# A change to a kernel

A Trainium2 kernel in raw Bass. Each change is traced through the code before it is run; then its result is given, and at the end why.

## The inputs

From the reference program:

~~~python
kernel_name = 'mk_adaln_d1_jaxref_r8_5e3a0b'
~~~

The reference program's inputs, by name, type and shape:

~~~text
L0_attn_x: float32 [4, 1024, 128]
L0_attn_W_q: float32 [128, 128]
L0_attn_W_k: float32 [128, 128]
L0_attn_W_v: float32 [128, 128]
L0_attn_W_o: float32 [128, 128]
L0_ffn_sg: float32 [352, 128]
L0_ffn_su: float32 [352, 128]
L0_ffn_sd: float32 [128, 352]
L0_ffn_rg: float32 [7, 352, 128]
L0_ffn_ru: float32 [7, 352, 128]
L0_ffn_rd: float32 [7, 128, 352]
L0_ffn_wr: float32 [7, 128]
L0_ffn_rb: float32 [7]
L0_c: float32 [4, 128]
L0_wmod: float32 [128, 768]
~~~

## The kernel

This version passes the check below. Parts that the changes do not touch are left out, as marked.

~~~python
from contextlib import ExitStack
import numpy as np
import concourse.bass as bass
from concourse import mybir
F32 = mybir.dt.float32
BF16 = mybir.dt.bfloat16
I32 = mybir.dt.int32
F32R = mybir.dt.float32r
ALU = mybir.AluOpType
ACT = mybir.ActivationFunctionType
AX = mybir.AxisListType
B, S, D = 4, 1024, 128
NH, DK = 16, 8
HQ = 4
NG = NH // HQ
NQ = B * NG
T = 128
TB = S // T
NT = B * TB
CH = 512
NP = 3
RUNS = ((0, NP), (0, 2), (0, 1))
KR = sum(b - a for a, b in RUNS) * DK
HG = 64
KS = HG - NP
HC = HQ // 2
VW = 32
NE, NI = 7, 352
EX = NE + 1
IC = [(0, 128), (128, 128), (256, 96)]
EPS = 1e-5
SCALE = float(DK) ** -0.5
LOW = -3.0e38
CG = CH // T
DW = CH // 2
KW = S + DW
TOP = 2
GRP = 2
GB = B // GRP
GT = NT // GRP
GC = GB * S // CH
NC = GRP * GC
STG = (TOP * GB * S + NE * (T - 1)) // T
ST = GRP * STG
RW = D + 2 * NE
SB = 4
SU = 3 * SB
CST, _at = {}, 0
for _name, _w in (("before", T), ("ones", T), ("steps", GT), ("tiles", STG), ("token", NT), ("pad", RW), ("spare", ST)):
    CST[_name] = (_at, _w)
    _at += _w
CSTW = _at
def key_tile(c, k, at=None):
    q0 = max(0, k - CG * c) * T
    return c, k, q0, q0 if at is None else at
STEPS = [[key_tile(0, 0)], [key_tile(0, 2)], [key_tile(0, 1), key_tile(0, 3, 0)],
         [key_tile(1, 0)], [key_tile(1, 1)], [key_tile(1, 2)], [key_tile(1, 6)], [key_tile(1, 3)], [key_tile(1, 4)],
         [key_tile(1, 5), key_tile(1, 7, 0)]]
NS = len(STEPS)
FROM = [min(at for _, _, _, at in tiles) for tiles in STEPS]
UNTIL = [max(at + CH - q0 for _, _, q0, at in tiles) for tiles in STEPS]
CHUNK_END = [sum(tiles[0][0] <= c for tiles in STEPS) for c in range(S // CH)]
MASKED = [sum(k >= CG * c for tiles in STEPS[:s + 1] for c, k, _, _ in tiles) for s in range(NS)]
assert sorted(t[:2] for tiles in STEPS for t in tiles) == [(c, k) for c in range(S // CH) for k in range(CG * (c + 1))]
assert all(sum(CH - q0 for _, _, q0, _ in tiles) == UNTIL[s] - FROM[s] for s, tiles in enumerate(STEPS))
HEAD_BANKS = [
    [(0, 0, T, True), (2, 0, 3 * T, True)],
    [(1, 0, 2 * T, True), (5, CH, 2 * T, True)],
    [(3, 0, CH, True)],
    [(4, CH, T, True), (6, CH, 3 * T, True)],
    [(7, CH, CH, True)],
] + [[(q, 0, CH, False)] for q in range(CG, TB)]
assert TB == 2 * CG == 8 and sum(w for bank in HEAD_BANKS for _, _, w, _ in bank) == T * TB * (TB + 1) // 2
SLOTS = 3
RING = 3
PAIRED = ((7, 6), (7, 6))
SPARE_BANKS = [[(s, p) for s in range(NS) if STEPS[s][0][0] == 1 - j and FROM[s] >= DW for p in range(2)] for j in range(HC)]
DIFF_AT = {at: (2 - j, j, q) for j in range(2) for at, q in zip(SPARE_BANKS[j], PAIRED[j])}
def halves(rows):
    rows = sorted(rows, reverse=True)
    return [tuple(sorted(rows[k:k + 2])) for k in range(0, len(rows), 2)]
def whole_pieces(j, paired):
    masked = [("masked", 2 * j + g, tuple((q, k0, w) for q, k0, w, _ in bank))
              for bank in HEAD_BANKS if bank[0][3] for g in range(2)]
    return masked + [("plain", 2 * j + g, ((q, 0, CH),)) for q in range(CG, TB) if q not in paired for g in range(2)]
def left_pieces(j, paired):
    return [("left", 2 * j + g, rows) for rows in halves(paired) for g in range(2)]
def early_pieces(j, paired):
    inner, units, out = whole_pieces(j, paired), halves(paired), []
    for t, rows in enumerate(units):
        part = inner[len(inner) * t // len(units):len(inner) * (t + 1) // len(units)]
        out += [("diff", 2 * j + g, rows) for g in range(2)] + part[:2]
        out += [("left", 2 * j + g, rows) for g in range(2)] + part[2:]
    return out
def piece_cost(kind, what):
    return len(what) * (DW + 75) if kind == "left" else sum(w + 70 for _, _, w in what)
def quad_pieces(n):
    near = [(n + 1,) + x for x in left_pieces(0, PAIRED[0]) + whole_pieces(1, PAIRED[1]) + left_pieces(1, PAIRED[1])]
    far = [(n + 2,) + x for x in whole_pieces(0, PAIRED[0])]
    whole = sum(piece_cost(k, w) for _, k, _, w in near + far)
    near, far = near if n + 1 < NQ else [], far if n + 2 < NQ else []
    slots = [((x + 1) / (NS * SLOTS), x) for x in range(NS * SLOTS)]
    plan, at = [], 0
    for k, (group, kind, h, what) in enumerate(near + far):
        slot = next((x for end, x in slots if at < end * whole), NS * SLOTS - 1)
        if kind == "left" and h >= 2:
            slot = max(slot, (SPARE_BANKS[1][0][0] + 1) * SLOTS)
        if near and k == len(near) + min(1, len(far)):
            plan.append((slot, "shift", n + 1, None, None))
        plan.append((slot, kind, group, h, what))
        at += piece_cost(kind, what)
    if near and not far:
        plan.append((7 * SLOTS, "shift", n + 1, None, None))
    units = {NQ - 2: range(4), NQ - 1: range(4, 2 * (B - 1))}.get(n, ())
    if units:
        order = [("turn", units[0])]
        for u in units[1:]:
            order += [("turn", u), ("project", u - 1)]
        order.append(("project", units[-1]))
        first = 3 * SLOTS if n == NQ - 2 else 2
        plan += [(first + k * (NS * SLOTS - first - 2) // len(order), kind, n, None, u)
                 for k, (kind, u) in enumerate(order)]
    out = []
    for x in range(NS * SLOTS):
        if x == 4 * SLOTS and n:
            out.append((x, "norm", n - 1, None, 1))
        if x == 7 * SLOTS:
            out.append((x, "norm", n, None, 0))
        out += [e for e in plan if e[0] == x]
    return out
def first_pieces():
    out = [(None, kind, 0, h, what) for j in range(HC) for kind, h, what in early_pieces(j, range(CG, TB))]
    out.append((None, "shift", 0, None, None))
    early = early_pieces(0, PAIRED[0])
    return out + [(None, kind, 1, h, what) for kind, h, what in early if kind != "left"]
RING_PIECES, RING_AT = [], {}
for _n, _pieces in [("first", first_pieces())] + [(n, quad_pieces(n)) for n in range(NQ)] + [("last", [(None, "norm", NQ - 1, None, 1)])]:
    RING_AT[_n] = range(len(RING_PIECES), len(RING_PIECES) + len(_pieces))
    RING_PIECES += _pieces
RING_INDEX = {e[1:]: x for x, e in enumerate(RING_PIECES)}
BY_ACT = {kind: [x for x, e in enumerate(RING_PIECES) if e[1] == kind] for kind in ("shift", "diff")}
BY_DVE = [x for x, e in enumerate(RING_PIECES) if e[1] not in BY_ACT]
TAKEN = {x: t for which in (BY_DVE, *BY_ACT.values()) for t, x in enumerate(which)}
LEFT_OF = {(e[2], e[3], q): x for x, e in enumerate(RING_PIECES) if e[1] == "left" for q in e[4]}
ABOVE = [[(RING_PIECES[x][2], RING_PIECES[x][3], q) for q in RING_PIECES[x][4]] for x in BY_ACT["diff"]]
ABOVE += [[(n + ahead, 2 * j + g, q) for g in range(2)] for n in range(NQ) for _, (ahead, j, q) in sorted(DIFF_AT.items()) if n + ahead < NQ]
ABOVE_AT = {key: t for t, keys in enumerate(ABOVE) for key in keys}
SHIFT_STEP = {RING_PIECES[x][2]: RING_PIECES[x][0] // SLOTS for x in BY_ACT["shift"] if RING_PIECES[x][0] is not None}
LAST_MAX = {n: max(x for x, e in enumerate(RING_PIECES) if e[2] == n and e[3] is not None) for n in range(NQ)}
FIRST_MAX = {n: min(x for x, e in enumerate(RING_PIECES) if e[2] == n and e[3] is not None) for n in range(NQ)}
def adaln_block(nc, x_d, wq_d, wk_d, wv_d, wo_d, sw_g_d, sw_u_d, sw_d_d, wr_d, rb_d, c_d, wmod_d,
                cos_d, sin_d, eye_d, tri_d, cst_d, ones_d, out_d):
    qs_d = nc.dram_tensor("q_parts_scratch", [NQ, NP, DK * HQ, S], BF16, kind="Internal").ap()
    ks_d = nc.dram_tensor("k_parts_scratch", [NQ, NP, DK * HQ, KW], BF16, kind="Internal").ap()
    slot_d = nc.dram_tensor("slot_rows_scratch", [ST * T, RW], F32, kind="Internal").ap()
    y_d = nc.dram_tensor("routed_results_scratch", [TOP * B * S + ST * T, D], F32, kind="Internal").ap()
    ctx = ExitStack()
    with ctx:
        def sb(name, shape, dt=F32, at=None):
            return (at or ctx).enter_context(nc.sbuf_tensor(name, shape, dt))
        def sem(name):
            return ctx.enter_context(nc.semaphore(name))
        xs = sb("xs", [T, NT, D])
        eye = sb("eye", [128, 128])
        wo = sb("wo", [D, D])
        gate_a = sb("gate_a", [128, B, D])
        wo_gated = sb("wo_gated", [D, B, D])
        gate_b = sb("gate_b", [128, B, D])
        mod2_rows = sb("mod2_rows", [128, 2, B, D])
        cst = sb("cst", [128, CSTW])
        mod1 = sb("mod1", [D, 2, B])
        mod2 = sb("mod2", [D, 2, B])
        y_in = [None, None]
        before_y = ExitStack()
        xn = sb("xn", [T, NT, D], at=before_y)
        before_y.close()
        h2_lo = sb("h2_lo", [D, NT * T], F32R, at=before_y)
        before_y.close()
        y_in[1] = sb("y_second", [T, NT, D])
        o_quads = xn[:].rearrange("p t d -> p (t d)").rearrange("p (k n e) -> p k n e", k=TB, n=NQ)
        o_rows = xn[:].rearrange("p t d -> p (t d)").rearrange("p (k b d) -> p k b d", k=TB, b=B)
        stats = sb("stats", [T, NT, 6])
        mean = sb("mean", [T, NT])
        part_a = sb("part_a", [T, NT])
        part_b = sb("part_b", [T, NT])
        rstd = sb("rstd", [T, NT])
        rb = sb("rb", [128, NE])
        nbias = sb("nbias", [T, NT])
        oT = sb("oT", [D, 2, CH])
        wr = sb("wr", [D, NE])
        hT = sb("hT", [D, 2, CH])
        att = ExitStack()
        v_all = sb("v_all", [T, NQ, TB, HQ * DK], at=att)
        qa, ka = [None] * 3, [None] * 3
        for m in (1, 2, 0):
            qa[m] = sb(f"qa{m}", [128, HC * S], BF16, at=att)
            ka[m] = sb(f"ka{m}", [128, HC * KW], BF16, at=att)
        above = sb("above", [T, HQ, TB - CG, DW], at=att)
        kd = sb("kd", [128, 2, DW], at=att)
        sb("spare", [T, 12 * CH - T - HQ * (TB - CG) * DW - 2 * DW - 3 * HC * DW // 2], at=att)
        v4 = [sb(f"v4_{m}", [T, TB, HQ, VW], at=att) for m in range(3)]
        tri = sb("tri", [T, CH], at=att)
        rowmax = [sb(f"rowmax{m}", [T, HQ, TB], at=att) for m in range(3)]
        leftmax = [sb(f"leftmax{m}", [T, HQ, TB - CG], at=att) for m in range(3)]
        mparts = [sb(f"mparts{m}", [HQ * TB, NP, T], BF16, at=att) for m in range(3)]
        mrest = sb("mrest", [HQ * TB, T], at=att)
        mneg = sb("mneg", [HQ * TB, T], at=att)
        junk = sb("junk", [T, RING, CH], at=att)
        outT = sb("outT", [128, 2, CH], at=att)
        recip = sb("recip", [T, CG, HQ], at=att)
        pre = ExitStack()
        wq = sb("wq", [D, 2, D], at=pre)
        wk = sb("wk", [D, 2, D], at=pre)
        wv = sb("wv", [D, D], at=pre)
        c_t = sb("c_t", [D, B], at=pre)
        c_s = sb("c_s", [D, B], at=pre)
        c_b = sb("c_b", [D, B, 128], at=pre)
        wmod = sb("wmod", [D, 6, D], at=pre)
        cos = sb("cos", [128, S], at=pre)
        sin = sb("sin", [128, S], at=pre)
        rot = sb("rot", [128, 2, 2, 2, CH], at=pre)
        qk_parts = sb("qk_parts", [128, 2, 2, NP, KW], BF16, at=pre)
        pre.close()
        probs = [sb(f"probs{m}", [T, HQ, CH], at=att) for m in range(4)]
        ws_hi = sb("ws_hi", [D, 2, NI], F32R, at=att)
        ws_lo = sb("ws_lo", [D, 2, NI], F32R, at=att)
        w_raw = sb("w_raw", [D, 2, 2, NI], at=att)
        wds = sb("wds", [128, len(IC), D], at=att)
        wds_gated = sb("wds_gated", [128, B, len(IC), D], at=att)
        gtmp = outT
        att.close()
        moe = ctx
        rows = sb("rows", [T, NT, RW], at=moe)
        h2_hi = sb("h2_hi", [D, NT * T], F32R, at=before_y)
        before_y.close()
        y_in[0] = sb("y_first", [T, NT, D], at=moe)
        w_hi = sb("w_hi", [D, NE, 2, NI], F32R, at=moe)
        w_lo = sb("w_lo", [D, NE, 2, NI], F32R, at=moe)
        wd = sb("wd", [128, NE, len(IC), D], at=moe)
        logit = sb("logit", [T, NT, NE], at=moe)
        prob = sb("prob", [T, NT, NE], at=moe)
        rank = sb("rank", [T, GT, NE], at=moe)
        chosen = sb("chosen", [T, GT, NE], at=moe)
        rsum = sb("rsum", [T, GT], at=moe)
        sel = sb("sel", [T, NT, NE], at=moe)
        pick = sb("pick", [T, GT, NE], at=moe)
        tot = sb("tot", [T, GT, NE], at=moe)
        scan = sb("scan", [T, 2, GT, NE], at=moe)
        reached = sb("reached", [T, NE, GT], at=moe)
        tcount = sb("tcount", [T, NE], at=moe)
        tend = sb("tend", [T, 2, NE], at=moe)
        tbase = sb("tbase", [T, NE], at=moe)
        passed = sb("passed", [1, STG, NE], at=moe)
        expert_f = sb("expert_f", [1, STG], at=moe)
        expert = sb("expert", [1, ST], I32, at=moe)
        slot_f = sb("slot_f", [T, TOP, GT], at=moe)
        slot = sb("slot", [T, TOP, NT], I32, at=moe)
        beats = sb("beats", [T, GT, NE, NE], at=moe)
        sg = sb("sg", [128, 2, NI], at=moe)
        srow = sb("srow", [T, SB, RW], at=moe)
        s_weight = sb("s_weight", [T, ST], at=moe)
        s_dest = sb("s_dest", [T, SU], I32, at=moe)
        shared_only = ExitStack()
        sgs = sb("sgs", [128, 3, CH], at=shared_only)
        hid = sb("hid", [128, 2, len(IC), CH], at=shared_only)
        shared_only.close()
        acc = sb("acc", [T, 2, CG, D], at=moe)
        h_hi = sb("h_hi", [D, 2, T], F32R, at=moe)
        h_lo = sb("h_lo", [D, 2, T], F32R, at=moe)
        hid_s = sb("hid_s", [T, 2, NI], at=moe)
        hidT = sb("hidT", [128, 2, len(IC), T], at=moe)
        y_s = sb("y_s", [T, SB, D], at=moe)
        ps = ctx.enter_context(nc.psum_tensor("ps", [128, 8, CH], F32))
        s_c = sem("s_c")
        s_wmod = sem("s_wmod")
        s_eye = sem("s_eye")
        s_wqkv = sem("s_wqkv")
        s_rope = sem("s_rope")
        s_ones = sem("s_ones")
        s_in = sem("s_in")
        s_x = [sem(f"s_x_row{b}") for b in range(B)]
        s_link = sem("s_link")
        s_glink = sem("s_glink")
        s_csilu = sem("s_csilu")
        s_mod1ps = sem("s_mod1ps")
        s_rstd = sem("s_rstd")
        s_vzero = sem("s_vzero")
        s_gsign = sem("s_gsign")
        s_gmag = sem("s_gmag")
        s_gates = sem("s_gates")
        s_cb = sem("s_cb")
        s_modps = sem("s_modps")
        s_mod = sem("s_mod")
        s_wo = sem("s_wo")
        s_raw = sem("s_raw")
        s_var = sem("s_var")
        s_std = sem("s_std")
        s_seen_act, s_seen_pool, s_seen_dve = sem("s_seen_act"), sem("s_seen_pool"), sem("s_seen_dve")
        s_xn = sem("s_xn")
        s_tp = sem("s_tp")
        s_hT = sem("s_hT")
        s_qk = sem("s_qk")
        s_prod = sem("s_prod")
        s_sum = sem("s_sum")
        s_hi = sem("s_hi")
        s_rest = sem("s_rest")
        s_mid = sem("s_mid")
        s_v = sem("s_v")
        s_v_free = sem("s_v_free")
        s_parts = sem("s_parts")
        s_spill = [sem(f"s_spill{m}") for m in range(2)]
        s_qk_in = [sem(f"s_qk_in{m}") for m in range(3)]
        s_ring = sem("s_ring")
        s_ring_free = sem("s_ring_free")
        s_shift_free = sem("s_shift_free")
        s_above = sem("s_above")
        s_kd = sem("s_kd")
        s_kd_hi = sem("s_kd_hi")
        s_kd_rest = sem("s_kd_rest")
        s_kd_mid = sem("s_kd_mid")
        s_kd_low = sem("s_kd_low")
        s_mrest = sem("s_mrest")
        s_mid_part = sem("s_mid_part")
        s_rowmax = sem("s_rowmax")
        s_mparts = sem("s_mparts")
        s_m_in = [sem(f"s_m_in{m}") for m in range(3)]
        s_scores = sem("s_scores")
        s_exp = sem("s_exp")
        s_mask = sem("s_mask")
        s_pv = sem("s_pv")
        s_outT = sem("s_outT")
        s_v4 = sem("s_v4")
        s_ot = sem("s_ot")
        s_oT = sem("s_oT")
        s_proj = sem("s_proj")
# ... lines 336 to 393 left out
        def quad(i, r):
            return 3 * i + r
        def third(i, r):
            return i + r // 3
        def ring_bank(x):
            return 5 + x % RING
        def ring_written(eng, x):
            eng.wait_ge(s_ring, x + 1)
        def ring_taken(eng, x):
            if x >= 0:
                eng.wait_ge({"shift": s_shift_free, "diff": s_above}.get(RING_PIECES[x][1], s_ring_free), TAKEN[x] + 1)
        def quads(eng, body):
            body(0, 0)
            for n in range(1, NQ):
                body((n - 1) // 3, (n - 1) % 3 + 1)
        def slot_steps(eng, first, last, body):
            for s in range(first, last + 1):
                body(0, s)
        def tile(i, r, lag):
            t = SU * i + (r - lag)
            if isinstance(t, int) and not 0 <= t < ST:
                return None
            return t, (r - lag) % SB, SU // SB * i + (r - lag) // SB
        FIRST_PART = (slice(0, TB), slice(TB, NT))
        TURN = (5, 6)
        GROUPED = 7
        PART = (slice(0, (B - 1) * TB), slice((B - 1) * TB, NT))
        GTILES = [slice(g * GT, (g + 1) * GT) for g in range(GRP)]
        def turned(n):
            return hT[:, n % 2, :] if n % 4 < 2 else oT[:, n % 2, :]
        def needs(eng, semaphore, value):
            if not (isinstance(value, int) and value <= 0):
                eng.wait_ge(semaphore, value)
        @block.sync
        def _(sp):
# ... lines 429 to 439 left out
            def spill(b):
                for p, cut in enumerate((s_hi, s_mid, s_parts)):
                    for w, scr in enumerate((qs_d, ks_d)):
                        sp.wait_ge(cut, (b * 2 + 1) * 2 + w + 1)
                        if w:
                            sp.wait_ge((s_kd_hi, s_kd_mid, s_kd_low)[p], b + 1)
                        at = NP - 1 - p if w else p
                        dst = scr[b * NG:(b + 1) * NG, at, :, :].rearrange("g r s -> r g s")
                        sp.dma_start(dst, qk_parts[:, b % 2, w, p, 0:KW if w else S]).then_inc(s_spill[b % 2], 16)
# ... lines 449 to 462 left out
            def load_shift(i, r):
                m = r % 3
                sp.wait_ge(s_mparts, quad(i, r) + 1)
                for g in range(2):
                    for p in range(NP):
                        row = g * HG + KS + p
                        sp.dma_start(qa[m][row:row + 1, :].rearrange("o (a t) -> o a t", t=T),
                                     mparts[m][g * HC * TB:(g + 1) * HC * TB, p, :]).then_inc(s_m_in[m], 16)
            UNIT = 16 * 2 * NP
# ... lines 472 to 497 left out
            def load_expert(e):
                if e == 0:
                    sp.wait_ge(s_ws_lo, 1)
                elif e >= 2:
                    sp.wait_ge(s_wlo, e - 1)
                sp.dma_start(w_raw[:, e % 2, 0, :], sw_g_d[1 + e, :, :]).then_inc(s_wraw[e % 2], 16)
                sp.dma_start(w_raw[:, e % 2, 1, :], sw_u_d[1 + e, :, :]).then_inc(s_wraw[e % 2], 16)
# ... lines 505 to 512 left out
            def load_rows(i, r):
                at = tile(i, r, -SB - 1)
                if at:
                    t, j, times = at
                    needs(sp, s_rowT, t - SB + 1)
                    needs(sp, s_meta, t - SB + 1)
                    sp.dma_start(srow[:, j, :], slot_d[bass.ds(t * T, T), :]).then_inc(s_srow[j], 16)
# ... lines 520 to 532 left out
            def read_results(g):
                for j in range(SB):
                    sp.wait_ge(s_y_out[j], 16 * ((STG * (g + 1) + SB - 1 - j) // SB))
                for n in range(g * GC, (g + 1) * GC):
                    for k in range(TOP):
                        sp.dma_start(y_in[k][:, n * CG:(n + 1) * CG, :], yv[k, :, n * CG:(n + 1) * CG, :]).then_inc(s_y_in[n], 16)
            def store(g):
                for n in range(g * GC, (g + 1) * GC):
                    sp.wait_ge(s_res, n + 1)
                    sp.dma_start(ov[:, n * CG:(n + 1) * CG, :], xs[:, n * CG:(n + 1) * CG, :]).then_inc(s_out, 16)
# ... lines 543 to 557 left out
            def values(i, r):
                m = r % 3
                nc.gpsimd.tensor_copy(v4[m][:, :, :, 0:DK],
                                      v_all[:, bass.ds(quad(i, r), 1), :, :].rearrange("p n k (h d) -> p (n k) h d", h=HQ)
                                      ).then_inc(s_v4, 1)
# ... lines 563 to 601 left out
            def shared_weights(n):
                if n == 0:
                    pool.wait_ge(s_ws_hi, 1)
                    nc.gpsimd.tensor_tensor(ws_lo[:], w_raw[:, 0, :, :], ws_hi[:].bitcast(F32), ALU.subtract).then_inc(s_ws_lo, 1)
                else:
                    c, (i0, w) = n - 1, IC[n - 1]
                    pool.wait_ge(s_wds, 16 * len(IC))
                    nc.gpsimd.tensor_tensor(wds_gated[0:w, :, c, :], wds[0:w, c:c + 1, :].to_broadcast((w, B, D)),
                                            gate_b[0:w, :, :], ALU.mult).then_inc(s_wds_gated, 1)
            def shift_parts(n):
                part = [mparts[n % 3][:, p, :] for p in range(NP)]
                pool.wait_ge(s_shift_free, n + 1)
                nc.gpsimd.tensor_tensor(mrest[:], mneg[:], part[0], ALU.subtract).then_inc(s_mrest, 1)
                pool.wait_ge(s_mrest, n + 1)
                nc.gpsimd.tensor_copy(part[1], mrest[:]).then_inc(s_mid_part, 1)
                pool.wait_ge(s_mid_part, n + 1)
                nc.gpsimd.tensor_tensor(part[2], mrest[:], part[1], ALU.subtract).then_inc(s_mparts, 1)
                pool.wait_ge(s_mparts, n + 1)
# ... lines 620 to 641 left out
            def scatter(k, t):
                nc.gpsimd.indirect_dma_start(slot_d, bass.IndirectOffsetOnAxis(ap=slot[:, k, t:t + 1], axis=0),
                                             rows[:, t, :], None).then_inc(s_scatter[t // GT], 16)
            def modulate_rows(n):
                b, ts = n * CG // TB, slice(n * CG, (n + 1) * CG)
                pool.wait_ge(s_tp2, n + 1)
                pool.sem_inc(s_seen_pool, 1)
                nc.gpsimd.tensor_tensor(rows[:, ts, 0:D], rows[:, ts, 0:D],
                                        mod2_rows[:, 1, b:b + 1, :].to_broadcast((T, CG, D)), ALU.mult).then_inc(s_scaled, 1)
                pool.wait_ge(s_scaled, n + 1)
                pool.sem_inc(s_seen_pool, 1)
                nc.gpsimd.tensor_tensor(rows[:, ts, 0:D], rows[:, ts, 0:D],
                                        mod2_rows[:, 0, b:b + 1, :].to_broadcast((T, CG, D)), ALU.add).then_inc(s_rows, 1)
# ... lines 655 to 663 left out
            def scatter_second(n):
                k, t = n // GT, GT + n % GT
                if n % GT == 0:
                    pool.wait_ge(s_slot, TOP + k + 1)
                scatter(k, t)
# ... lines 669 to 721 left out
            def normalise1(n):
                act.wait_ge(s_rstd, 1)
                for t in range(n * CG, (n + 1) * CG):
                    last = nc.scalar.activation(xn[:, t, :], xs[:, t, :], ACT.Identity, scale=rstd[:, t:t + 1],
                                                bias=nbias[:, t:t + 1])
                last.then_inc(s_xn, 1)
            def modulate(n):
                b, u = n // 2, n % 2
                act.wait_ge(s_tp, n + 1)
                act.sem_inc(s_seen_act, 1)
                nc.scalar.activation(hT[:, u, :], ps[:, u, :], ACT.Identity, scale=mod1[:, 0, b:b + 1],
                                     bias=mod1[:, 1, b:b + 1]).then_inc(s_hT, 1)
# ... lines 734 to 764 left out
            def shift_out(n):
                x = RING_INDEX["shift", n, None, None]
                neg = ps[0:HQ * TB, ring_bank(x), 0:T]
                ring_written(act, x)
                if n:
                    act.wait_ge(s_mparts, n)
                nc.scalar.activation(mneg[:], neg, ACT.Copy, scale=-1.0)
                nc.scalar.activation(mparts[n % 3][:, 0, :], neg, ACT.Copy, scale=-1.0).then_inc(s_shift_free, 1)
            def room_above(keys):
                if keys[0][0]:
                    ring_taken(act, max(LEFT_OF[n - 1, h, q] for n, h, q in keys))
            def keep_above(x):
                _, _, n, h, rows = RING_PIECES[x]
                room_above(ABOVE[TAKEN[x]])
                ring_written(act, x)
                nc.scalar.activation(above[:, h, rows[0] - CG:rows[-1] - CG + 1, :],
                                     ps[:, ring_bank(x), 0:len(rows) * DW].rearrange("p (q w) -> p q w", w=DW), ACT.Relu).then_inc(s_above, 1)
            def keep_beside(n, s, p):
                ahead, j, q = DIFF_AT[s, p]
                if n + ahead < NQ:
                    room_above(ABOVE[ABOVE_AT[n + ahead, 2 * j, q]])
                    nc.scalar.activation(above[:, 2 * j:2 * j + 2, q - CG, :], ps[:, 2 * p:2 * p + 2, 0:DW], ACT.Relu).then_inc(s_above, 1)
            def copy_out(i, r, c):
                n = quad(i, r)
                act.wait_ge(s_pv, n * NS + CHUNK_END[c])
                if n:
                    ring_written(act, RING_INDEX["norm", n - 1, None, c])
                nc.scalar.activation(outT[:, c, :], ps[:, 4, :], ACT.Copy).then_inc(s_outT, 1)
# ... lines 793 to 819 left out
            def deviation(g):
                ts = PART[g]
                act.wait_ge(s_var2, g + 1)
                nc.scalar.activation(rstd[:, ts], rstd[:, ts], ACT.Sqrt).then_inc(s_std2, 1)
            def normalise(n):
                act.wait_ge(s_rstd2, 1 if n * CG < PART[0].stop else 2)
                for t in range(n * CG, (n + 1) * CG):
                    last = nc.scalar.activation(rows[:, t, 0:D], xs[:, t, :], ACT.Identity, scale=rstd[:, t:t + 1],
                                                bias=nbias[:, t:t + 1])
                last.then_inc(s_xn2, 1)
            def modulate2(n):
                b, u = n * CG // TB, n % 2
                act.wait_ge(s_tp2, n + 1)
                needs(act, s_lg, n - 3)
                needs(act, s_split2, n - 3)
                act.sem_inc(s_seen_act, 1)
                nc.scalar.activation(turned(n), ps[:, TURN[u], :], ACT.Identity, scale=mod2[:, 0, b:b + 1],
                                     bias=mod2[:, 1, b:b + 1]).then_inc(s_hT2, 1)
                nc.scalar.activation(h2_hi[:, n * CH:(n + 1) * CH], ps[:, TURN[u], :], ACT.Identity,
                                     scale=mod2[:, 0, b:b + 1], bias=mod2[:, 1, b:b + 1]).then_inc(s_h2_hi, 1)
            def first_part(e):
                act.wait_ge(s_wraw[e % 2], 32 * (e // 2 + 1))
                nc.scalar.activation(w_hi[:, e, :, :], w_raw[:, e % 2, :, :], ACT.Copy).then_inc(s_whi, 1)
            def exp7(g):
                act.wait_ge(s_max7, g + 1)
                nc.scalar.activation(prob[:, GTILES[g], :], logit[:, GTILES[g], :], ACT.Exp).then_inc(s_exp7, 1)
            def silu(n):
                for c, (i0, w) in enumerate(IC):
                    g = n * len(IC) + c
                    act.wait_ge(s_gu, g + 1)
                    needs(act, s_hid, g - len(IC) + 1)
                    nc.scalar.activation(sgs[0:w, c, :], ps[0:w, 2 * (g % 2), :], ACT.Silu).then_inc(s_silu, 1)
# ... lines 852 to 925 left out
        def _(dve):
            chain = [0]
            def link(ins):
                chain[0] += 1
                ins.then_inc(s_link, 1)
                dve.wait_ge(s_link, chain[0])
            V = nc.vector
            dve.sem_inc(s_prod, 2)
            dve.sem_inc(s_hT, 2)
            def tile_stats(t0, count):
                for j in range(count):
                    V.bn_stats(stats[:, bass.ds(t0 + j, 1), :].rearrange("p o s -> p (o s)"),
                               xs[:, bass.ds(t0 + j, 1), :].rearrange("p o s -> p (o s)"))
            def variance(ts, done):
                m0, q0, m1, q1 = stats[:, ts, 1], stats[:, ts, 2], stats[:, ts, 4], stats[:, ts, 5]
                link(V.drain())
                V.tensor_tensor(part_a[:, ts], m0, m1, ALU.subtract)
                V.tensor_tensor(part_b[:, ts], q0, q1, ALU.add)
                link(V.tensor_tensor(mean[:, ts], m0, m1, ALU.add))
                V.tensor_tensor(part_a[:, ts], part_a[:, ts], part_a[:, ts], ALU.mult)
                V.tensor_scalar(part_b[:, ts], part_b[:, ts], 1.0 / D, EPS, ALU.mult, ALU.add)
                link(V.tensor_scalar(mean[:, ts], mean[:, ts], 0.5, None, ALU.mult))
                V.scalar_tensor_tensor(rstd[:, ts], part_a[:, ts], 0.25, part_b[:, ts], ALU.mult, ALU.add).then_inc(done, 1)
            def scale1(g):
                ts = FIRST_PART[g]
                dve.wait_ge(s_std, g + 1)
                link(V.reciprocal(rstd[:, ts], rstd[:, ts]))
            def scale2(g):
                ts = PART[g]
                dve.wait_ge(s_std2, g + 1)
                link(V.reciprocal(rstd[:, ts], rstd[:, ts]))
                V.scalar_tensor_tensor(nbias[:, ts], mean[:, ts], -1.0, rstd[:, ts], ALU.mult, ALU.mult).then_inc(s_rstd2, 1)
# ... lines 958 to 986 left out
                def products(w):
                    dve.wait_ge(s_qk, n * 2 + w + 1)
                    if n >= 2:
                        dve.wait_ge(s_parts, (n - 2) * 2 + w + 1)
                    V.tensor_tensor(ra[w], ps[:, 2 + 2 * w, :], cos[:, cols], ALU.mult)
                    V.tensor_tensor(rb_[w], ps[:, 3 + 2 * w, :], sin[:, cols], ALU.mult).then_inc(s_prod, 1)
                def rotated(w):
                    dve.wait_ge(s_prod, n * 2 + w + 3)
                    V.tensor_tensor(ra[w], ra[w], rb_[w], ALU.add).then_inc(s_sum, 1)
                def rest(w):
                    dve.wait_ge(s_hi, n * 2 + w + 1)
                    V.tensor_tensor(rb_[w], ra[w], qk_parts[:, b % 2, w, 0, cols], ALU.subtract).then_inc(s_rest, 1)
# ... lines 999 to 1004 left out
            def masked_maxima(m, bank, h, parts):
                at = 0
                for q, k0, w in parts:
                    last = V.tensor_tensor_reduce(out=junk[:, bank - 5, at:at + w], in0=ps[:, bank, at:at + w],
                                                  in1=tri[:, CH - w:CH], scale=1.0, scalar=LOW, op0=ALU.add, op1=ALU.max,
                                                  accum_out=rowmax[m][:, h, q:q + 1])
                    at += w
                return last
            def full_max(m):
                V.tensor_tensor(rowmax[m][:, :, CG:TB], rowmax[m][:, :, CG:TB], leftmax[m][:], ALU.max).then_inc(s_rowmax, 1)
            dve.wait_ge(s_in, 16 * 5)
            def ring_item(x):
                _, kind, n, h, what = RING_PIECES[x]
                m, bank = n % 3, ring_bank(x)
                if kind in BY_ACT:
                    return
                ring_written(dve, x)
                if h is not None:
                    row = h % 2 * HC + h // 2
                    dve.sem_inc(s_seen_dve, 1)
                    if kind == "masked":
                        last = masked_maxima(m, bank, row, what)
                    elif kind == "left":
                        dve.wait_ge(s_above, max(ABOVE_AT[n, h, q] for q in what) + 1)
                        for k, q in enumerate(what):
                            cols = slice(k * DW, (k + 1) * DW)
                            last = V.tensor_tensor_reduce(out=junk[:, bank - 5, cols], in0=ps[:, bank, cols],
                                                          in1=above[:, h, q - CG, :], scale=1.0, scalar=LOW, op0=ALU.add,
                                                          op1=ALU.max, accum_out=leftmax[m][:, row, q - CG:q - CG + 1])
                    else:
                        q = what[0][0]
                        last = V.reduce_max(leftmax[m][:, row, q - CG:q - CG + 1], ps[:, bank, :], AX.X)
                    last.then_inc(s_ring_free, 1)
                    if x == LAST_MAX[n]:
                        ring_taken(dve, x)
                        full_max(m)
                elif kind == "turn":
                    V.tensor_copy(oT[:, what % 2, :], ps[:, bank, :]).then_inc(s_ring_free, 1)
                elif kind == "project":
                    xt = xs[:, what * CG:(what + 1) * CG, :]
                    V.tensor_tensor(xt, xt, ps[:, bank, :].rearrange("p (j d) -> p j d", j=CG), ALU.add).then_inc(s_ring_free, 1)
                    ring_taken(dve, x)
                    tile_stats(what * CG, CG)
                elif kind == "norm":
                    if RING_PIECES[x - 1][1] == "norm":
                        ring_taken(dve, x - 1)
                    c = what
                    src = ps[:, bank, :].rearrange("p (j h w) -> p j h w", j=CG, h=HQ)
                    V.reciprocal(recip[:], src[:, :, :, DK]).then_inc(s_link, 1)
# ... lines 1054 to 1065 left out
            def chunk(n):
                return slice(n * CG, (n + 1) * CG)
# ... lines 1068 to 1076 left out
            def second2(n):
                cols = slice(n * CH, (n + 1) * CH)
                dve.wait_ge(s_h2_hi, n + 1)
                dve.sem_inc(s_seen_dve, 1)
                V.tensor_tensor(h2_lo[:, cols], turned(n), h2_hi[:, cols].bitcast(F32), ALU.subtract).then_inc(s_split2, 1)
            def logits(n):
                dve.wait_ge(s_lg, n + 1)
                V.tensor_tensor(logit[:, chunk(n), :], ps[:, TURN[n % 2], 0:CG * NE].rearrange("p (j e) -> p j e", j=CG),
                                rb[:].unsqueeze(1).to_broadcast((T, CG, NE)), ALU.add).then_inc(s_lg_free, 1)
            def table(name, p=128):
                at, w = CST[name]
                return cst[0:p, at:at + w]
            def over(x, n):
                return x.unsqueeze(2).to_broadcast((T, GT, n))
            def softmax_shift(g):
                x = logit[:, GTILES[g], :]
                dve.wait_ge(s_lg_free, (g + 1) * GC)
                link(V.tensor_reduce(rsum[:], x, AX.X, ALU.max))
                V.tensor_tensor(x, x, over(rsum[:], NE), ALU.subtract).then_inc(s_max7, 1)
            def softmax_scale(g):
                x = prob[:, GTILES[g], :]
                dve.wait_ge(s_exp7, g + 1)
                link(V.reduce_sum(rsum[:], x, AX.X))
                link(V.reciprocal(rsum[:], rsum[:]))
                link(V.tensor_tensor(x, x, over(rsum[:], NE), ALU.mult))
# ... lines 1102 to 1117 left out
            def weights(g):
                x = prob[:, GTILES[g], :]
                link(V.tensor_tensor(x, x, sel[:, GTILES[g], :], ALU.mult))
                link(V.reduce_sum(rsum[:], x, AX.X))
                link(V.reciprocal(rsum[:], rsum[:]))
                V.tensor_tensor(rows[:, GTILES[g], D:D + NE], x, over(rsum[:], NE), ALU.mult)
                V.scalar_tensor_tensor(rows[:, GTILES[g], D + NE:RW], rank[:], float(B * S),
                                       over(table("token")[:, GTILES[g]], NE), ALU.mult, ALU.add)
            def prefix(g):
                dve.wait_ge(s_prefix, g + 1)
                total = ps[:, GROUPED, GT * NE:2 * GT * NE].rearrange("p (t e) -> p t e", t=GT)
                V.tensor_copy(tot[:], total)
                link(V.tensor_copy(scan[:, 0, :, :], total))
                cur, step = 0, 1
                while step < GT:
                    V.tensor_copy(scan[:, 1 - cur, 0:step, :], scan[:, cur, 0:step, :])
                    link(V.tensor_tensor(scan[:, 1 - cur, step:GT, :], scan[:, cur, step:GT, :],
                                         scan[:, cur, 0:GT - step, :], ALU.add))
                    cur, step = 1 - cur, 2 * step
                return scan[:, cur, :, :]
# ... lines 1138 to 1152 left out
            def slots(g, incl):
                before = ps[:, GROUPED, 0:GT * NE].rearrange("p (t e) -> p t e", t=GT)
                link(V.tensor_tensor(tot[:], incl, tot[:], ALU.subtract))
                link(V.tensor_tensor(tot[:], tot[:], before, ALU.add))
                link(V.tensor_tensor(tot[:], tot[:], tbase[:].unsqueeze(1).to_broadcast((T, GT, NE)), ALU.add))
                link(V.tensor_tensor(rows[:, GTILES[g], D + NE:RW].bitcast(I32), rows[:, GTILES[g], D + NE:RW], tot[:], ALU.subtract))
                for k in range(TOP):
                    link(V.tensor_scalar(pick[:], rank[:], float(k), None, ALU.is_equal))
                    link(V.tensor_tensor(chosen[:], pick[:], tot[:], ALU.mult))
                    link(V.reduce_sum(slot_f[:, k, :], chosen[:], AX.X))
                    V.tensor_copy(slot[:, k, GTILES[g]], slot_f[:, k, :]).then_inc(s_slot, 1)
            def experts(g, end):
                link(V.tensor_tensor(passed[:], table("tiles", 1).unsqueeze(2).to_broadcast((1, STG, NE)),
                                     end[0:1, :].unsqueeze(1).to_broadcast((1, STG, NE)), ALU.is_ge))
                link(V.reduce_sum(expert_f[:], passed[:], AX.X))
                V.tensor_scalar(expert[:, g * STG:(g + 1) * STG], expert_f[:], float(NE - 1), None, ALU.min).then_inc(s_expert, 1)
            def modulate_rows(n):
                b, ts = n * CG // TB, chunk(n)
                dve.wait_ge(s_tp2, n + 1)
                dve.sem_inc(s_seen_dve, 1)
                link(V.tensor_tensor(rows[:, ts, 0:D], rows[:, ts, 0:D],
                                     mod2_rows[:, 1, b:b + 1, :].to_broadcast((T, CG, D)), ALU.mult))
                V.tensor_tensor(rows[:, ts, 0:D], rows[:, ts, 0:D],
                                mod2_rows[:, 0, b:b + 1, :].to_broadcast((T, CG, D)), ALU.add).then_inc(s_rows_second, 1)
            def hidden(n, c):
                g, (i0, w) = n * len(IC) + c, IC[c]
                dve.wait_ge(s_silu, g + 1)
                if n >= 2:
                    dve.wait_ge(s_dn, n - 1)
                V.tensor_tensor(hid[0:w, n % 2, c, :], sgs[0:w, c, :], ps[0:w, 2 * (g % 2) + 1, :], ALU.mult).then_inc(s_hid, 1)
            def shared_sum(n):
                dve.wait_ge(s_dn, n + 1)
                V.tensor_tensor(xs[:, chunk(n), :], xs[:, chunk(n), :], ps[:, 4, :].rearrange("p (j d) -> p j d", j=CG),
                                ALU.add).then_inc(s_shared, 1)
            def second_part(e):
                dve.wait_ge(s_whi, e + 1)
                V.tensor_tensor(w_lo[:, e, :, :], w_raw[:, e % 2, :, :], w_hi[:, e, :, :].bitcast(F32),
                                ALU.subtract).then_inc(s_wlo, 1)
# ... lines 1191 to 1266 left out
            def combine(n, part):
                ts = chunk(n)
                if part == 0:
                    dve.wait_ge(s_y_in[n], 16 * TOP)
                    link(V.tensor_tensor(acc[:, n % 2, :, :], y_in[0][:, ts, :], y_in[1][:, ts, :], ALU.add))
                elif part == 1:
                    link(V.tensor_tensor(acc[:, n % 2, :, :], acc[:, n % 2, :, :],
                                         gate_b[:, n * CG // TB:n * CG // TB + 1, :].to_broadcast((T, CG, D)), ALU.mult))
                else:
                    V.tensor_tensor(xs[:, ts, :], xs[:, ts, :], acc[:, n % 2, :, :], ALU.add).then_inc(s_res, 1)
# ... lines 1277 to 1301 left out
        def _(pe):
            MM = nc.tensor.matmul
# ... lines 1304 to 1309 left out
            def turn(n):
                u = n % 2
                pe.wait_ge(s_xn, n + 1)
                pe.wait_ge(s_hT, n + 1)
                for j in range(CG):
                    last = nc.tensor.transpose(ps[:, u, j * T:(j + 1) * T], xn[:, n * CG + j, :], eye[:])
                last.then_inc(s_tp, 1)
# ... lines 1317 to 1342 left out
            def row_scores(m, bank, h, parts):
                g0, c0, d0 = h % 2 * HG, h // 2 * S, h // 2 * KW
                at = 0
                for q, k0, w in parts:
                    last = MM(ps[:, bank, at:at + w], qa[m][g0:g0 + KS, c0 + q * T:c0 + (q + 1) * T],
                              ka[m][g0:g0 + KS, d0 + k0:d0 + k0 + w], start=True, stop=True)
                    at += w
                return last
            def ring_write(x):
                _, kind, n, h, what = RING_PIECES[x]
                m, bank = n % 3, ring_bank(x)
                ring_taken(pe, x - RING)
                if h is not None:
                    if x == FIRST_MAX[n]:
                        pe.wait_ge(s_qk_in[m], (n // 3 + 1) * (2 * 2 * len(RUNS) * 16))
                    parts = what
                    if kind in ("diff", "left"):
                        parts = tuple((q, S if kind == "diff" else DW, DW) for q in what)
                    last = row_scores(m, bank, h, parts)
                elif kind == "turn":
                    b, u = what // 2, what % 2
                    for j in range(CG):
                        last = nc.tensor.transpose(ps[:, bank, j * T:(j + 1) * T], o_rows[:, u * CG + j, b, :], eye[:])
                elif kind == "project":
                    b, u = what // 2, what % 2
                    pe.wait_ge(s_wo, 1)
                    ring_taken(pe, RING_INDEX["turn", n, None, what])
                    for j in range(CG):
                        last = MM(ps[:, bank, j * D:(j + 1) * D], oT[:, u, j * T:(j + 1) * T], wo_gated[:, b, :],
                                  start=True, stop=True)
                elif kind == "shift":
                    pe.wait_ge(s_rowmax, n + 1)
                    last = nc.tensor.transpose(ps[0:HQ * TB, bank, 0:T],
                                               rowmax[m][:].rearrange("p h q -> p (h q)"), eye[:])
                else:
                    pe.wait_ge(s_outT, 2 * n + what + 1)
                    for j in range(CG):
                        last = nc.tensor.transpose(ps[:, bank, j * T:(j + 1) * T], outT[:, what, j * T:(j + 1) * T], eye[:])
                last.then_inc(s_ring, 1)
            pe.wait_ge(s_v_free, 2 * B)
# ... lines 1383 to 1406 left out
                def ring_entries(slot):
                    while todo and RING_PIECES[todo[0]][0] <= slot:
                        h = RING_PIECES[todo[0]][3]
                        ring_write(todo.pop(0))
                        group[0] = h % 2 if h is not None else None
# ... lines 1412 to 1448 left out
            def turn_normalised(n):
                u = n % 2
                pe.wait_ge(s_xn2, n + 1)
                if n < 2:
                    pe.wait_ge(s_ring_free, len(BY_DVE))
                else:
                    pe.wait_ge(s_h2_hi, n - 1)
                    pe.wait_ge(s_lg_free, n - 1)
                for j in range(CG):
                    last = nc.tensor.transpose(ps[:, TURN[u], j * T:(j + 1) * T], rows[:, n * CG + j, 0:D], eye[:])
                last.then_inc(s_tp2, 1)
            def router(n):
                pe.wait_ge(s_h2_hi, n + 1)
                for j in range(CG):
                    last = MM(ps[:, TURN[n % 2], j * NE:(j + 1) * NE], turned(n)[:, j * T:(j + 1) * T], wr[:], start=True, stop=True)
                last.then_inc(s_lg, 1)
            def counts(g):
                pe.wait_ge(s_sel, g + 1)
                needs(pe, s_slot, TOP * g)
                for name, at in (("before", 0), ("ones", 1)):
                    c0, w = CST[name]
                    last = MM(ps[:, GROUPED, at * GT * NE:(at + 1) * GT * NE], cst[:, c0:c0 + w],
                              sel[:, GTILES[g], :].rearrange("p t e -> p (t e)"), start=True, stop=True)
                last.then_inc(s_prefix, 1)
            def gate_up(n, pieces=range(len(IC))):
                cols = slice(n * CH, (n + 1) * CH)
                for c in pieces:
                    i0, w = IC[c]
                    at = n * len(IC) + c
                    needs(pe, s_hid, at - 1)
                    pe.wait_ge(s_split2, n + 1)
                    for g in range(2):
                        trio = ((ws_hi, h2_hi[:, cols]), (ws_lo, h2_hi[:, cols]), (ws_hi, h2_lo[:, cols]))
                        for k, (wt, ht) in enumerate(trio):
                            last = MM(ps[0:w, 2 * (at % 2) + g, :], wt[:, g, i0:i0 + w], ht, start=(k == 0), stop=(k == 2))
                    last.then_inc(s_gu, 1)
            def down(n):
                pe.wait_ge(s_hid, (n + 1) * len(IC))
                needs(pe, s_shared, n)
                for j in range(CG):
                    for c, (i0, w) in enumerate(IC):
                        last = MM(ps[:, 4, j * D:(j + 1) * D], hid[0:w, n % 2, c, j * T:(j + 1) * T],
                                  wds_gated[0:w, n * CG // TB, c, :], start=(c == 0), stop=(c == len(IC) - 1))
                last.then_inc(s_dn, 1)
# ... lines 1493 to 1540 left out
            def expert_of(i, t, r):
                if r in known and r >= 0 and known[r][0] is i:
                    return known[r][1]
                known[r] = i, load_expert(t)
                return known[r][1]
            def load_expert(t):
                return pe.value_load(expert[0:1, bass.ds(t, 1)], min_val=0, max_val=NE - 1)
# ... lines 1548 to 1587 left out
_INS = ["x", "wq", "wk", "wv", "wo", "gate", "up", "down", "wr", "rb", "c", "wmod", "cos", "sin", "eye", "tri", "cst", "ones"]
def kernel(L0_attn_x, L0_attn_W_q, L0_attn_W_k, L0_attn_W_v, L0_attn_W_o, L0_ffn_sg, L0_ffn_su, L0_ffn_sd,
# ... lines 1590 to 1592 left out
    def rows(w, swap):
        w = np.asarray(w).reshape(NG, HQ, DK, D)
        if swap:
            w = w[:, :, [d ^ 1 for d in range(DK)], :]
        return w.transpose(2, 1, 0, 3).reshape(D, D).T
    def both(w):
        return np.stack([rows(w, False), rows(w, True)])
# ... lines 1600 to 1606 left out
    cst = {"before": np.arange(T)[:, None] < np.arange(T)[None, :], "ones": np.ones((T, T)),
           "steps": np.tile(T * np.arange(GT), (T, 1)), "tiles": np.tile(np.arange(STG), (T, 1)),
# ... lines 1609 to 1612 left out
    def experts(shared, routed):
        return np.concatenate([np.asarray(shared)[None], np.asarray(routed)])
# ... lines 1615 to 1625 left out
    for name, a in zip(_INS, vals):
        a = np.ascontiguousarray(a)
        arrays[f"in_{name}"] = a
        args.append(nc.dram_tensor(f"in_{name}", a.shape, mybir.dt.from_np(a.dtype), kind="ExternalInput").ap())
    out = nc.dram_tensor("out", (B * S, D), F32, kind="ExternalOutput").ap()
# ... lines 1631 to 1634 left out
~~~

## The check

Each version is built for the chip and then run in the instruction-level simulator with its race detector on. The run must end, and the outputs must be finite and agree with the reference within bounds. A version can fail by a data race, a semaphore race, a deadlock, NaN or inf, wrong values, a read of memory that it has not written, or a refusal by the build. The simulator fills memory that was never written with NaN and refuses most reads of bytes that still belong to an earlier tile. The race detector takes semaphore waits and drains, with what follows from them, as order. Queue order serves between TensorE's matmuls and transposes, except in the row-tile case below; on another engine it does not order a compute instruction's write after an earlier compute instruction's read, whatever the distance. It also counts as data races, when nothing orders them, two engines on one PSUM bank and 32-partition quadrant, reads included; two matmuls from different row tiles of one tiling mode into one bank and quadrant; and two Pool instructions in which different Q7 cores both read or both write the same 16 partitions, the cores being counted from each operand's start partition. A wait on an engine's compute instruction covers its earlier compute instructions. Most reads of SBUF or PSUM bytes last written under another tensor's name are refused, padding included.

## Change 1, to the kernel above

~~~diff
--- before.py
+++ after.py
@@ -73,7 +73,7 @@
 assert TB == 2 * CG == 8 and sum(w for bank in HEAD_BANKS for _, _, w, _ in bank) == T * TB * (TB + 1) // 2
 SLOTS = 3
 RING = 3
-PAIRED = ((7, 6), (7, 6))
+PAIRED = ((), ())
 SPARE_BANKS = [[(s, p) for s in range(NS) if STEPS[s][0][0] == 1 - j and FROM[s] >= DW for p in range(2)] for j in range(HC)]
 DIFF_AT = {at: (2 - j, j, q) for j in range(2) for at, q in zip(SPARE_BANKS[j], PAIRED[j])}
 def halves(rows):
~~~

### Trace

1. The single hunk sets `PAIRED` from `((7, 6), (7, 6))` to `((), ())`. It feeds `DIFF_AT`, `left_pieces`, `early_pieces`, `quad_pieces` and `first_pieces`, and through these the tables `RING_PIECES`, `TAKEN`, `LEFT_OF`, `ABOVE`, `FIRST_MAX` and `LAST_MAX`. Buffers concerned are `above`, `rowmax`, `leftmax` and PSUM ring banks 5 to 7. Semaphores concerned are `s_ring`, `s_ring_free`, `s_above`, `s_shift_free` and `s_rowmax`.

2. Do the tables still build? `zip(SPARE_BANKS[j], ())` yields nothing, so `DIFF_AT` is empty. `left_pieces(j, ())` is empty, since `halves([])` is `[]`. `SPARE_BANKS[1][0][0]` is read only for `kind == "left"`, so that branch is not taken. `ABOVE` keeps only the `diff` entries of group 0, and its second part adds nothing. No index fails here.

3. Group 0, from `early_pieces(j, range(CG, TB))`: `halves` gives (6, 7) and (4, 5), so two units. The `masked` pieces number 5 banks times 2 = 10 for each j, split five and five over the units, all emitted with `diff` and `left`. For `left`, `s_above` is waited at `ABOVE_AT + 1`; each key is still in `ABOVE` from a group 0 `diff`. `room_above` looks up `LEFT_OF` only when `keys[0][0]` is nonzero, so the missing lefts of later groups are never asked for. Group 0 remains complete.

4. Steady groups: in `quad_pieces(n)`, near is `whole_pieces(1, ())` for group n+1: 10 masked and 4*2 = 8 plain, 18 pieces. Far is `whole_pieces(0, ())` for group n+2, another 18. For n = 0 that is group 1 with heads 2 and 3, and group 2 with heads 0 and 1. For n = 7, group 8 gets heads 2 and 3, having received heads 0 and 1 as far pieces of n = 6. At n = 14 far is empty and `shift` for group 15 goes to slot 21; near costs half of `whole`, so its pieces fall in roughly slots 0 to 14, before the shift. At n = 15 both are empty. Groups 2 to 15 get all four heads, the plain `reduce_max` over 512 columns replacing the diff/left pair.

5. Does the shift ever precede its maxima? For n = 0 it is inserted at k = 18 + 1 = 19, after every near piece, with a nondecreasing slot. `LAST_MAX[1]` is therefore a near piece of quad 0, and `full_max` raises `s_rowmax` before PE's `pe.wait_ge(s_rowmax, n + 1)`. The order is intact; no deadlock shows in the printed lines.

6. Who supplies group 1's heads 0 and 1? Far starts at n + 2 = 2, and near of n = 0 carries only j = 1. The remaining source is `early = early_pieces(0, PAIRED[0])`. Inside, `inner` holds 18 pieces, but they are appended only in `for t, rows in enumerate(units)`. With `units = halves(()) = []` the loop runs zero times and `out` is `[]`. `first_pieces` then adds nothing for group 1. Before the change one unit emitted all of `inner`. So 18 maxima of group 1 are lost.

7. Which bytes does this leave? m = 1 % 3 = 1; heads 0 and 1 give `row = h % 2 * HC + h // 2`, that is 0 and 2. `rowmax[1][:, 0, :]`, `rowmax[1][:, 2, :]` and the same rows of `leftmax[1]` get no `accum_out` or `reduce_max`. Group 1 is the first user of slot 1; the next, group 4, writes later. `pre` is allocated after `rowmax` and `leftmax` within `att`, so its earlier writes do not cover them. Printed lines hold no memset of either tensor.

8. The first reader is VectorE: at `x == LAST_MAX[1]`, `V.tensor_tensor(rowmax[m][:, :, CG:TB], rowmax[m][:, :, CG:TB], leftmax[m][:], ALU.max)` takes all four rows. On rows 0 and 2 both operands are the fill value, NaN, so the maximum is NaN. `shift` then transposes all of `rowmax[1]`. The Trainium skill describes that transpose as a matmul against the identity. `mneg` and `mparts` follow, going into `qa[1]` and on to scores and the exponential.

9. Remaining place: `keep_beside` would index `DIFF_AT[s, p]`; its caller is in the left-out lines, so nothing is decided there. Ring reuse still goes through `ring_taken(pe, x - RING)` with `TAKEN` recomputed.

10. Weighing: the missing maxima of group 1 are certain on every schedule. They are never-written bytes, not bytes of another tile, so the forecast is NaN appearing at `full_max(1)`. A report as an unwritten read is the near alternative.

Verdict before the run: it produces NaN or inf (chance of passing: 4 in 100).

### Result

The version read memory that it had not written, or went out of bounds.

~~~text
RuntimeError: Attempt to read data for sbuf tensor rowmax1 (id: 44) accessed memory that's partially uninitialized
~~~

## Trying a fix

Step 6 found it: `early_pieces(0, ())` has no units, so its loop appends none of the 18 entries in `inner`. The message's `rowmax1` is the tensor of slot 1 in step 7, partly unwritten when `full_max` reads it. The repair must emit `inner` when no rows are paired.

~~~diff
--- before.py
+++ after.py
@@ -87,5 +87,6 @@
     return [("left", 2 * j + g, rows) for rows in halves(paired) for g in range(2)]
 def early_pieces(j, paired):
-    inner, units, out = whole_pieces(j, paired), halves(paired), []
+    inner, units = whole_pieces(j, paired), halves(paired)
+    out = [] if units else list(inner)
     for t, rows in enumerate(units):
         part = inner[len(inner) * t // len(units):len(inner) * (t + 1) // len(units)]
~~~

Group 1 now gets all 18 maxima of heads 0 and 1, so every row of `rowmax1` and `leftmax1` is written before `full_max`. Group 0 still has two units and is unchanged. `TAKEN`, `FIRST_MAX` and `LAST_MAX` follow the longer list. The steady shift moves from slot 17 to slot 15, still step 5. The risk is a left-out line that relies on the old piece positions or on `DIFF_AT`, though the failing version already built with that table empty. Chance of passing: 85 in 100.

The patched version passed the check.

The run confirms that group 1's missing pieces were the whole obstacle: with `inner` emitted for an empty `units`, the check passes, though the patched version was not run on a chip. The patch cures the fault, adds no semaphore wait and keeps `PAIRED` empty. Group 0 still uses its `diff` and `left` pieces. What the try calls "all 18 maxima" are 18 pieces, which hold 24 maxima. The forecast's risk from left-out lines did not come about in the run. The printed lines show no other place to mend.

## Why change 1 failed

The case is decided by the check's refusal of a read of unwritten memory. `full_max` takes all four head rows at once, so the two rows that group 1's early pieces should have filled are read whether or not those pieces were issued.

By the code a chip could be harmed (not run): the softmax shift of two heads would come from leftover bytes.

The trace in hindsight. The cause was found, but the predicted form was wrong: NaN was forecast, and the run was stopped as an unwritten read.

Step 6 decided it. False there: "18 maxima of group 1 are lost"; 18 pieces are lost, holding 24 maxima (8 masked rows and 4 plain, times two heads).

Step 10 is false in "so the forecast is NaN appearing at `full_max(1)`": the read itself is refused, the alternative it ranked second. For the same reason step 8's "so the maximum is NaN" and the spread it describes never came about.

Step 7's doubt about a memset is settled for `rowmax1` by the message. Step 9 rested on left-out lines; the patched version shows that an empty `DIFF_AT` stops nothing there.

To carry over. When a schedule constant is emptied, run each generator on the empty value and check whether unrelated work is emitted only inside a loop over it. Then compare the rows still written with the rows the next reader takes; under this check, bytes never written are mostly reported at that read, before any NaN spreads.
